# A change to a kernel

A Trainium2 kernel in raw Bass. Each change is traced through the code before it is run; then its result is given, and at the end why.

## The inputs

From the reference program:

~~~python
kernel_name = 'mk_seq_postln_d1_jaxref_r8_e687d2'
_drawn_inputs = setup_inputs
def setup_inputs(seed: int=0):
    np.random.seed(seed)
    _w = jnp.asarray
    def _L0_attn_setup():
        import jax, jax.numpy as jnp
        import numpy as np
        DIM = 128
        HEADS = 16
        HEAD_DIM = DIM // HEADS
        FEAT = 32
        B, N = (4, 512)
        def _elu1(x):
            return jnp.where(x > 0, x + 1.0, jnp.exp(x))
        key = jax.random.key(seed)
        k_x, k_qkv, k_proj, k_wo, k_bo = jax.random.split(key, 5)
        x = jax.random.normal(k_x, (B, N, DIM), dtype=jnp.float32)
        w_qkv = jax.random.normal(k_qkv, (DIM, 3 * DIM), dtype=jnp.float32) * (1.0 / np.sqrt(DIM))
        proj_matrix = jax.random.normal(k_proj, (HEADS, HEAD_DIM, FEAT), dtype=jnp.float32) * (1.0 / np.sqrt(HEAD_DIM))
        w_out = jax.random.normal(k_wo, (DIM, DIM), dtype=jnp.float32) * (1.0 / np.sqrt(DIM))
        b_out = jax.random.normal(k_bo, (DIM,), dtype=jnp.float32) * 0.01
        return {'x': x, 'w_qkv': w_qkv, 'proj_matrix': proj_matrix, 'w_out': w_out, 'b_out': b_out}
    _L0_attn_in = _L0_attn_setup()
    def _L0_ffn_setup():
        import jax, jax.numpy as jnp
        import numpy as np
        B, S, H, F, E = (4, 256, 128, 512, 8)
        key = jax.random.key(seed)
        ks = jax.random.split(key, 8)
        s = 1.0 / np.sqrt(H)
        sf = 1.0 / np.sqrt(F)
        return {'x': jax.random.normal(ks[0], (B, S, H), jnp.float32), 'wr': jax.random.uniform(ks[1], (H, E), jnp.float32, -s, s), 'br': jax.random.uniform(ks[2], (E,), jnp.float32, -s, s), 'w1': jax.random.uniform(ks[3], (E, H, F), jnp.float32, -s, s), 'b1': jax.random.uniform(ks[4], (E, F), jnp.float32, -s, s), 'w2': jax.random.uniform(ks[5], (E, F, H), jnp.float32, -sf, sf), 'b2': jax.random.uniform(ks[6], (E, H), jnp.float32, -sf, sf)}
    _L0_ffn_in = _L0_ffn_setup()
    _d = {'L0_attn_x': _L0_attn_in['x'], 'L0_attn_w_qkv': _L0_attn_in['w_qkv'], 'L0_attn_proj_matrix': _L0_attn_in['proj_matrix'], 'L0_attn_w_out': _L0_attn_in['w_out'], 'L0_attn_b_out': _L0_attn_in['b_out'], 'L0_ffn_wr': _L0_ffn_in['wr'], 'L0_ffn_br': _L0_ffn_in['br'], 'L0_ffn_w1': _L0_ffn_in['w1'], 'L0_ffn_b1': _L0_ffn_in['b1'], 'L0_ffn_w2': _L0_ffn_in['w2'], 'L0_ffn_b2': _L0_ffn_in['b2']}
    _x0 = _d['L0_attn_x']
    _d['L0_attn_x'] = jax.random.normal(jax.random.fold_in(jax.random.key(seed), 1), (4, 1024, 128), dtype=_x0.dtype)
    del _x0
    return _d
def setup_inputs(seed=0):
    import zlib
    import numpy as np
    out = dict(_drawn_inputs(seed))
    spreads = {}
    factors = {'L0_ffn_b1': 3.144}
    for name, (base, spread) in spreads.items():
        noise = np.random.default_rng([zlib.crc32(name.encode()), seed]).standard_normal(out[name].shape)
        drawn = base * np.exp(spread * noise) if base else spread * noise
        out[name] = jnp.asarray(drawn.astype(out[name].dtype))
    for name, factor in factors.items():
        out[name] = (out[name] * factor).astype(out[name].dtype)
    return out
~~~

## The kernel

This version passes the check below. Parts that the changes do not touch are left out, as marked.

~~~python
from contextlib import ExitStack
import concourse.bass as bass
from concourse import mybir
F32 = mybir.dt.float32
F32R = mybir.dt.float32r
BF16 = mybir.dt.bfloat16
I32 = mybir.dt.int32
ALU = mybir.AluOpType
ACT = mybir.ActivationFunctionType
AX = mybir.AxisListType
ENG = mybir.EngineType
P = 128
LN_EPS = 1e-5
DEN_EPS = 1e-8
def build(nc, x, w_qkv, proj, w_out, b_out, wr, br, w1, b1, w2, b2, out):
    B, N, D = x.shape
    H, HD, F = proj.shape
    E, _, FF = w1.shape
# ... lines 19 to 21 left out
    G = T // GT
    NF = H * F
    C = NF // P
    HC = H // C
    CD = HC * HD
    FC = FF // P
    NT = T + E - 1
# ... lines 29 to 37 left out
    with ctx:
        def sb(name, shape, dt=F32):
            return ctx.enter_context(nc.sbuf_tensor(name, shape, dt))
        def sem(name):
            return ctx.enter_context(nc.semaphore(name))
        pair = [ctx.enter_context(nc.psum_tensor(f"pair{i}", [P, 1024], F32)) for i in range(3)]
        bank = [pair[i // 2][:, (i % 2) * 512:(i % 2 + 1) * 512] for i in range(6)]
        bank += [ctx.enter_context(nc.psum_tensor(f"bank{i}", [P, 512], F32)) for i in range(6, 8)]
        ident = sb("ident", [P, P])
        before = sb("before", [P, P], BF16)
# ... lines 48 to 70 left out
        WB = 6
        w1_slot = sb("w1_slot", [P, WB, FF])
        WX = FF + D + FC
        w2_sb = sb("w2_sb", [P, E * WX])
        w2_parts = w2_sb[:, :].rearrange("p (e x) -> p e x", e=E)
        b1_rows = sb("b1_rows", [E * FC, P])
# ... lines 77 to 93 left out
        qfeat = sb("qfeat", [P, 2, C, 512])
# ... lines 95 to 108 left out
        is_top = sb("is_top", [P, GT, E])
        tops_so_far = sb("tops_so_far", [P, GT, E])
        same_tile = sb("same_tile", [P, GT, E])
        onehot = sb("onehot", [P, GT + 1, E], BF16)
        next_row = sb("next_row", [P, E])
        row_of = sb("row_of", [P, GT, E])
        row_pick = sb("row_pick", [P, GT, E])
        dest = sb("dest", [P, XR, GT], I32)
        used_i = sb("used_i", [1, E], I32)
        tiles_i = sb("tiles_i", [1, E], I32)
        tiles_f = sb("tiles_f", [1, E])
        ones_e = sb("ones_e", [1, E])
        first_tiles = sb("first_tiles", [1, E])
        left = sb("left", [1, E])
        kept = sb("kept", [1, E - 1])
        base = sb("base", [1, 1])
        tiles_end = sb("tiles_end", [1, E + 1])
        second_end = sb("second_end", [1, E + 1])
        second_tiles = sb("second_tiles", [1, E])
        both_tiles = sb("both_tiles", [1, E])
        jump = sb("jump", [1, E - 1])
        tile_no = sb("tile_no", [1, NT])
        past = sb("past", [1, NT, E - 1])
        past_jump = sb("past_jump", [1, NT, E - 1])
        t_expert = sb("t_expert", [1, NT])
        t_jump = sb("t_jump", [1, NT])
        t_row = sb("t_row", [1, NT])
        row_tab = sb("row_tab", [1, NT], I32)
        w_tab = sb("w_tab", [1, NT], I32)
        e_tab = sb("e_tab", [1, NT], I32)
        PR = 8
        PC = 3
        NPF = E * CAP // (P * PR * PC)
        assert NPF * P * PR * PC == E * CAP
        pad_rows = sb("pad_rows", [P, PR, RW])
# ... lines 144 to 150 stand in the diff
        rstd3 = sb("rstd3", [P, NT])
        ln_eps = sb("ln_eps", [P, 1])
        log3 = sb("log3", [P, 3])
        inv3 = sb("inv3", [P, 3])
        var_inv = sb("var_inv", [P, 3])
        half_less = sb("half_less", [P, 3])
        bits_half = sb("bits_half", [P, 4], I32)
        guess = sb("guess", [P, 2, 4])
        var_guess = sb("var_guess", [P, 4])
        less_half = sb("less_half", [P, 4])
        w_in = sem("w_in")
        proj_in = sem("proj_in")
        wr_in = sem("wr_in")
        wout_in = sem("wout_in")
        const_in = sem("const_in")
        w1_loaded = [sem(f"w1_loaded{i}") for i in range(WB)]
        b1_in = sem("b1_in")
        b1_turned = sem("b1_turned")
        b1_ready = sem("b1_ready")
        ffn_in = sem("ffn_in")
        zeroed = sem("zeroed")
        ones_ready = sem("ones_ready")
        ident_ready = sem("ident_ready")
        mask_ready = sem("mask_ready")
        pool_consts = sem("pool_consts")
        pads_ready = sem("pads_ready")
        w_turned = sem("w_turned")
        w_turn_kept = sem("w_turn_kept")
        proj_ready = sem("proj_ready")
        w_feat_pre = sem("w_feat_pre")
        w_high = sem("w_high")
        w_low = sem("w_low")
        wr_mean = sem("wr_mean")
        wr_mid_ready = sem("wr_mid_ready")
        wr_high = sem("wr_high")
# ... lines 186 to 235 left out
        row_ready = sem("row_ready")
        pick_ready = sem("pick_ready")
        next_ready = sem("next_ready")
# ... lines 239 to 243 left out
        xs_turned = sem("xs_turned")
        xsT_ready = sem("xsT_ready")
        hid_pre = sem("hid_pre")
        hT_ready = sem("hT_ready")
        y_pre = sem("y_pre")
        yx_ready = sem("yx_ready")
# ... lines 250 to 255 left out
        inv3_ready = sem("inv3_ready")
        root_step = sem("root_step")
        apart_set = sem("apart_set")
        guess_step = sem("guess_step")
        y_ready = sem("y_ready")
        stored = sem("stored")
        TAB_E, TAB_A, TAB_B, TAB_C = 8, 14, 33, 49
        def reach(eng, s, count):
            if not isinstance(count, int) or count > 0:
                eng.wait_ge(s, count)
        def offset(eng, kind, table, t, most, first=TAB_A):
            if t == 0:
                eng.wait_ge(tab_step, first)
            if t == NA:
                eng.wait_ge(tab_step, TAB_B)
            if t == NB:
                eng.wait_ge(tab_step, TAB_C)
            return nc.values_load(table[0:1, t:t + 1], engines=(kind,), min_val=0, max_val=most,
                                  skip_runtime_bounds_check_because="made on the chip from counts that add up")
        def product(out, weights, moving, spans, start=True):
            for w, m in ((0, 0), (0, 1), (1, 0)):
                for to, of in spans:
                    last = nc.tensor.matmul(out[:, to], weights[:, w, :], moving[:, m, of], start=(start and w + m == 0), stop=(w == 1))
            return last
        HALF = NF // 2
        UT, UB = T // 2, TB // 2
        def pair_sums(u):
            return u - (u + 1) // UB if u > 0 else 0
        def summed(u):
            return u % UB < UB - 1
        kv_spans = [(slice(0, HALF), slice(0, HALF)), (slice(512, 512 + HALF + D + E), slice(HALF, NF + D + E))]
        keys = [pair[i][:, :].rearrange("p (a f) -> p a f", a=2)[:, :, 0:HALF] for i in range(3)]
        values = [pair[i][:, 512 + HALF:512 + HALF + D + E] for i in range(3)]
        kvT_part = [pair[i][:, HALF:512] for i in range(3)]
        kv_bank, xT_bank = bank[6], bank[7]
# ... lines 291 to 303 stand in the diff
        BATCHES = [range(0, 6), range(29, 32), range(32, 34), range(34, 37)]
        ROOTS = [range(t, t + 4) for t in range(6, 26, 4)] + [range(26, 29)]
        ROOT_OF = {t: n for n, tiles in enumerate(ROOTS) for t in tiles}
        ROOT_STEPS = 12
        ROOT_FROM = {tiles[-1] + 1 + i: (n, 4 * i) for n, tiles in enumerate(ROOTS) for i in range(ROOT_STEPS // 4)}
        ALONE = BATCHES[-1][-1] + 1
        assert ALONE == NT - 2
        LAST_OF = {tiles[-1]: j for j, tiles in enumerate(BATCHES)}
        BATCH_OF = {t: j for j, tiles in enumerate(BATCHES) for t in tiles}
        LAST_ROWS = len(BATCHES[-1])
        MOST_ROWS = max(len(tiles) for tiles in BATCHES)
        NORMALISED_IN = {s: (s - 6,) for s in range(6, 28)}
        NORMALISED_IN |= {28: (22, 23), 29: (24,), 30: (25,), 31: (26,), 32: (27, 28), 33: (29, 30), 34: (31,), 35: (32, 33)}
        POWER_BEFORE = {27: 1, 30: 2, 34: 3}
        assert MOST_ROWS <= 6
        assert sorted(t for tiles in NORMALISED_IN.values() for t in tiles) == list(range(ALONE - LAST_ROWS))
        assert all(BATCHES[BATCH_OF[t]][-1] <= s if t in BATCH_OF else ROOTS[ROOT_OF[t]][-1] + 3 <= s
                   for s, tiles in NORMALISED_IN.items() for t in tiles)
        def row_slot(t):
            return xs[:, t, :] if t < XS else xs_more[:, t - XS, :]
        block = ctx.enter_context(nc.Block(no_gpsimd_drain=True))
        @block.sync
        def _(sp):
            def load_x(g):
                sp.dma_start(x_all[:, g * GT:(g + 1) * GT, :], x_groups[g]).then_inc(x_loaded[g], 16)
            sp.dma_start(wqkv_sb[:, :], w_qkv).then_inc(w_in, 16)
            sp.dma_start(proj_sb[:, :], proj.rearrange("h d f -> (h d) f")).then_inc(proj_in, 16)
            sp.dma_start(wr_sb[:, :], wr).then_inc(wr_in, 16)
            load_x(0)
            sp.dma_start(wout_sb[:, 0:D], w_out).then_inc(wout_in, 16)
            sp.dma_start(bout_col[:, :], b_out.rearrange("(d a) -> d a", a=1)).then_inc(wout_in, 16)
            sp.dma_start(b1_rows[:, :], b1.rearrange("e (c p) -> (e c) p", p=P)).then_inc(b1_in, 16)
            load_x(1)
            sp.dma_start(bout_sb[:, :], b_out.rearrange("(a d) -> a d", a=1).to_broadcast([P, D])).then_inc(const_in, 16)
            sp.dma_start(br_sb[:, :], br.rearrange("(a d) -> a d", a=1).to_broadcast([P, E])).then_inc(const_in, 16)
# ... lines 339 to 347 left out
            for c in range(FC):
# ... lines 349 to 352 left out
            def load_rows(t):
                reach(sp, xs_turned, t - XS + 1)
                at = offset(sp, ENG.SP, row_tab, t, E * CAP - P)
                sp.dma_start(row_slot(t), sorted_rows[bass.ds(at, P), :]).then_inc(xs_loaded[t % XS], 16)
            def load_weights(t):
                reach(sp, hid_pre, t - WB + 1)
                at = offset(sp, ENG.SP, e_tab, t, (E - 1) * FF, TAB_E)
                sp.dma_start(w1_slot[:, t % WB, :], w1_pieces[bass.ds(at, FF), :].rearrange("(p c) d -> p (c d)", c=FC)
                             ).then_inc(w1_loaded[t % WB], 16)
# ... lines 362 to 367 left out
            for t in range(4, WB):
# ... lines 369 to 371 left out
            for t in range(WB, NA + 2):
# ... lines 373 to 391 left out
        def _(pool):
# ... lines 393 to 395 left out
            g_.memset(ident[:, :], 1.0).then_inc(zeroed, 1)
# ... lines 397 to 403 left out
            g_.affine_select(out=ident[:, :], in_=ident[:, :], compare_op=ALU.is_equal, fill=0.0, base=0,
# ... lines 405 to 437 left out
            def residual_base(g):
                tiles = slice(g * GT, (g + 1) * GT)
                pool.wait_ge(x_turned, (g + 1) * GT)
                g_.tensor_tensor(x_all[:, tiles, :], x_all[:, tiles, :],
                                 bout_sb[:, :].unsqueeze(1).to_broadcast([P, GT, D]), ALU.add).then_inc(xb_done, 1)
            def score_base(g):
# ... lines 444 to 447 left out
                g_.tensor_tensor(x_score[:, tiles, :], vals[:, at:at + GT, D:D + E],
                                 bout_score[:, :].unsqueeze(1).to_broadcast([P, GT, E]), ALU.add).then_inc(xw_ready, 1)
            def inverse_deviation(g):
                par = g % 2
                pool.wait_ge(ve_ready, g + 1)
                reach(pool, x1_ready, GT * (g - 1))
# ... lines 454 to 486 left out
            def keep_apart():
                reach(pool, apart_set, kept[0])
                g_.memset(apart[:, :], 0.0).then_inc(apart_set, 1)
                kept[0] += 1
            def store(t):
                pool.wait_ge(y_ready, t + 1)
                g_.indirect_dma_start(out=out_rows, out_offset=bass.IndirectOffsetOnAxis(ap=row_slot(t)[:, D:D + 1].bitcast(I32), axis=0),
                                      in_=row_slot(t)[:, 0:D], in_offset=None, bounds_check=last_token,
                                      oob_is_err=False).then_inc(stored, 16)
            def pair_sum(u):
                n = pair_sums(u)
                pool.wait_ge(k_done, 2 * u + 2)
                reach(pool, ksum_added, n - 1)
                at = 2 * u % KB
                g_.tensor_tensor(ksum[:, n % 2, :], kfeat[:, at, :], kfeat[:, at + 1, :], ALU.add).then_inc(ksum_ready, 1)
# ... lines 502 to 529 left out
        def _(pe):
            mm = nc.tensor.matmul
            def keep_awake(n):
                for _ in range(n):
                    mm(bank[5][:, :], ones_bf[:, :], share[:, :].to_broadcast([P, 512]), start=True, stop=True)
# ... lines 535 to 538 left out
            for i in range(2):
                nc.tensor.transpose(bank[0][:, i * P:(i + 1) * P], wqkv_sb[:, i * D:(i + 1) * D], ident[:, :]).then_inc(w_turned, 1)
# ... lines 541 to 543 left out
            def feature_weights(i, out):
                mm(out, wT[:, i, :], proj_diag[:, :, :].rearrange("p h f -> p (h f)"), start=True, stop=True).then_inc(w_feat_pre, 1)
            feature_weights(1, bank[2][:, :])
            pe.wait_ge(wr_in, 16)
            mm(bank[3][:, 0:E], mean_of[:, :], wr_sb[:, :], start=True, stop=True).then_inc(wr_mean, 1)
            def turn_group(g):
                pe.wait_ge(x_loaded[g], 16)
                reach(pe, xT_low, g)
                for i in range(GT):
                    nc.tensor.transpose(xT_bank[:, i * P:(i + 1) * P], x_all[:, g * GT + i, :], ident[:, :]).then_inc(x_turned, 1)
            def keys_values(t):
# ... lines 555 to 561 left out
                reach(pe, k_done, t - 2)
                reach(pe, v_ready, t - 2)
# ... lines 564 to 567 left out
            def add_to(a, weights, feats, start, stop):
                for k in range(C):
                    heads = slice(k * CD, (k + 1) * CD)
                    last = mm(kv_bank[heads, a * P:(a + 1) * P], weights(heads), feats[:, k * P:(k + 1) * P],
                              start=start, stop=stop, skip_group_check=True)
                return last
            def add_kv(t):
# ... lines 575 to 577 left out
                if t % TB == 0:
                    reach(pe, kvT_kept, b)
# ... lines 580 to 586 left out
            def turn_kv(b):
                pe.wait_ge(kvT_kept, b + 1)
                pe.wait_ge(k_done, min((b + 1) * TB + 2, T))
                for a in range(2):
                    last = nc.tensor.transpose(kvT_part[kvT_pair(b)][:, a * P:(a + 1) * P], kvT[:, a * P:(a + 1) * P], ident[:, :])
                last.then_inc(kvT_turned, 1)
            def other_weights():
                feature_weights(0, bank[5][:, :])
                pe.wait_ge(wout_in, 16 * 2)
                nc.tensor.transpose(bank[4][:, 0:P], wout_sb[:, 0:D], ident[:, :]).then_inc(wout_turned, 1)
                pe.wait_ge(b1_in, 16)
                nc.tensor.transpose(bank[6][:, 0:E * FC], b1_rows[:, :], ident[0:E * FC, 0:E * FC]).then_inc(b1_turned, 1)
            def score_weights():
                pe.wait_ge(woutT_ready, 1)
                pe.wait_ge(wr_mid_ready, 1)
                mm(bank[4][:, P:P + E], woutT[:, :], wr_mid[:, :], start=True, stop=True)
                mm(bank[4][:, P + E:P + 2 * E], bout_col[:, :].to_broadcast([P, P]), wr_mid[:, :], start=True, stop=True).then_inc(wout_pre, 1)
            def q_chunk(g, k):
                n = g * C + k
                reach(pe, q_done, n - QB + 1)
# ... lines 607 to 609 left out
                mm(q_bank[n % QB][:, :], ones_bf[:, :], share[:, :].to_broadcast([P, 512]), start=True, stop=False)
# ... lines 611 to 636 left out
            def attend_half(g, a, out, done):
                b = g * GT // TB
                for k in range(C):
                    heads = slice(k * CD, (k + 1) * CD)
                    at = (b * 2 + a) * D + k * CD
                    last = mm(out[heads, :], kv_diag[:, at:at + CD], qfeat[:, g % 2, k, :], start=True, stop=True, skip_group_check=True)
                last.then_inc(done, 1)
            def denominators(g):
                pe.wait_ge(q_done, C * (g + 1))
                pe.wait_ge(kv_kept, B)
                reach(pe, newton_ready, g)
                attend_half(g, 1, den_bank, den_pre)
            def numerators(g):
                reach(pe, attnT_ready, g)
                attend_half(g, 0, num_bank, attn_pre)
            def stay_awake(n, out):
                for _ in range(n):
                    mm(out, ones_bf[:, :], share[:, :].to_broadcast([P, 512]), start=True, stop=True)
            def project(g):
                pe.wait_ge(attnT_ready, g + 1)
                reach(pe, res_ready, g)
                reach(pe, mid_ready, g)
                for i in range(GT):
                    last = mm(o_tiles[:, i // 2, i % 2, :], attnT[:, g % 2, i * P:(i + 1) * P], wout_sb[:, :],
                              start=True, stop=True)
                last.then_inc(out_pre, 1)
            def ranks(g):
                pe.wait_ge(onehot_ready, g + 1)
                reach(pe, next_ready, g)
                reach(pe, row_ready, g)
                if g < G - 3:
                    pe.wait_ge(mid_ready, g + 2)
                mm(rank_slots(g), before[:, :], onehot[:, :, :].rearrange("p i e -> p (i e)"), start=True, stop=False)
                for i in range(GT):
                    last = mm(rank_slots(g)[:, (i + 1) * E:(GT + 1) * E], ones_bf[:, :],
                              onehot[:, i:i + 1, :].to_broadcast([P, GT - i, E]), start=False, stop=(i == GT - 1))
                last.then_inc(rank_pre, 1)
            def group_step(s):
                if 0 < s < G:
                    q_chunk(s, 0)
                    q_chunk(s, 1)
                    q_chunk(s, 2)
                if 0 <= s - 2 < G:
                    project(s - 2)
                if 0 <= s - 1 < G:
                    denominators(s - 1)
                    numerators(s - 1)
                if s < G:
                    q_chunk(s, 3)
                if 0 <= s - 3 < G:
                    ranks(s - 3)
            w_at = {}
            def weights_of(t):
                w_at[t] = offset(pe, ENG.PE, w_tab, t, (E - 1) * WX)
                if t == 0:
# ... lines 692 to 705 stand in the diff
                if t == 0:
                    pe.wait_ge(attnT_ready, G)
                if t == 2:
                    pe.wait_ge(res_ready, G)
                    pe.wait_ge(mid_ready, G)
# ... lines 711 to 725 stand in the diff
            pe.wait_ge(q_done, C * (G - 1) + 2)
            stay_awake(3, bank[0])
            denominators(G - 1)
            stay_awake(3, bank[0])
            project(G - 2)
            numerators(G - 1)
            turn(0)
            weights_of(0)
            stay_awake(2, bank[2])
            turn(1)
            weights_of(1)
            up(0)
            up(1)
            turn(2)
            weights_of(2)
            project(G - 1)
            down(0)
            ranks(G - 3)
            up(2)
            turn(3)
            weights_of(3)
            down(1)
            up(3)
            turn(4)
            weights_of(4)
            down(2)
            ranks(G - 2)
            for s in range(3, 7):
                up(s + 1)
                turn(s + 2)
                weights_of(s + 2)
                down(s)
            ranks(G - 1)
            for s in range(7, NT):
                tile_step(s)
        @block.scalar
        def _(act):
            a_ = nc.scalar
            a_.preload_act_table_set("natural_log_exp_and_others")
            act.wait_ge(w_turned, 2)
            a_.copy(wT[:, :, :].rearrange("p a b -> p (a b)"), bank[0][:, 0:2 * P]).then_inc(w_turn_kept, 1)
            act.wait_ge(ident_ready, 1)
            a_.copy(wkv_part[:, 0, NF:NF + D], wqkv_sb[:, 2 * D:3 * D]).then_inc(w_high, 1)
            def high_weights(part, of):
                a_.copy(part[:, 0, 0:NF], of).then_inc(w_high, 1)
            act.wait_ge(w_feat_pre, 1)
            high_weights(wkv_part, bank[2][:, :])
            def keep_xT(g):
                act.wait_ge(x_turned, (g + 1) * GT)
                a_.copy(xT_all[:, 0, g * 512:(g + 1) * 512], xT_bank[:, :]).then_inc(xT_high, 1)
            def exp_keys(t):
                act.wait_ge(kv_pre, t + 1)
                reach(act, k_done, t - 2)
                e = kexp[:, t % 3, :].rearrange("p (a f) -> p a f", a=2)
                if t % 2:
                    a_.activation(e, keys[t % 3], ACT.Relu, bias=zero[:, :], scale=-1.0).then_inc(k_neg, 1)
                    act.wait_ge(k_neg, t // 2 + 1)
                    a_.activation(kexp[:, t % 3, :], kexp[:, t % 3, :], ACT.Exp, bias=zero[:, :], scale=-1.0).then_inc(k_exp, 1)
                else:
                    a_.activation(e, keys[t % 3], ACT.Exp).then_inc(k_exp, 1)
            def keep_values(t):
# ... lines 787 to 789 left out
                a_.copy(vals[:, t % VB, :], values[t % 3]).then_inc(v_ready, 1)
            def keep_kvT(b):
                act.wait_ge(kv_added, (b + 1) * TB)
                reach(act, kvT_turned, b)
                a_.copy(kvT[:, :], kv_bank[:, 0:2 * P]).then_inc(kvT_kept, 1)
            def exp_q(g, k):
                n = g * C + k
                act.wait_ge(q_pre, n + 1)
                reach(act, q_done, n - QB + 1)
                if n in (0, 2, 3):
                    act.wait_ge(k_done, (T - 2, 0, T - 1, T)[n])
                a_.activation(qexp[:, (n + 2) % QB, :], q_bank[n % QB][:, :], ACT.Exp, bias=minus_one[:, :]).then_inc(q_exp, 1)
            keep_xT(0)
            act.wait_ge(w_feat_pre, 2)
            high_weights(wq_part, bank[5][:, :])
            act.wait_ge(wout_turned, 1)
            a_.copy(woutT[:, :], bank[4][:, 0:P]).then_inc(woutT_ready, 1)
            for u in range(UT + 2):
                if u == UT + 1:
                    exp_q(0, 0)
                    exp_q(0, 1)
                if u > UB and u % UB == 1:
                    keep_kvT(u // UB - 1)
                if 0 <= u < UT:
                    for t in (2 * u, 2 * u + 1):
                        exp_keys(t)
                        keep_values(t)
                if u % 2 == 0 and u // 2 + 1 < G:
                    keep_xT(u // 2 + 1)
            def inverse(g):
                act.wait_ge(den_pre, g + 1)
                reach(act, rden_ready, g - 1)
                a_.activation(den_inv[:, g % 2, :], den_bank[:, :], ACT.Ln, bias=den_eps[:, :]).then_inc(log_ready, 1)
                act.wait_ge(log_ready, g + 1)
                a_.activation(den_inv[:, g % 2, :], den_inv[:, g % 2, :], ACT.Exp, bias=zero[:, :], scale=-1.0).then_inc(inv_ready, 1)
            def layer_norm(g, tiles=range(GT)):
                par = g % 2
                act.wait_ge(shift_ready, g + 1)
                act.wait_ge(number_ready, g + 1)
                for i in tiles:
                    a_.activation(x1[:, g % XR, i, 0:D], res[:, par, i, :], ACT.Identity,
                                  bias=shift[:, par, i:i + 1], scale=rstd[:, par, i:i + 1]).then_inc(x1_ready, 1)
            def group_step(s):
                if 0 < s < G:
                    exp_q(s, 0)
                    exp_q(s, 1)
                if s < G:
                    exp_q(s, 2)
                if 0 <= s - 3 < G:
                    layer_norm(s - 3)
                if 0 <= s - 1 < G:
                    inverse(s - 1)
                if s < G:
                    exp_q(s, 3)
# ... lines 844 to 866 stand in the diff
            a_.preload_act_table_set("gelu_and_others")
            keep_rows(0)
            keep_rows(1)
            gelu(0)
            keep_rows(2)
            layer_norm(G - 3, (0, 1))
            gelu(1)
            keep_rows(3)
            layer_norm(G - 3, (2, 3))
            gelu(2)
            keep_rows(4)
            gelu(3)
            layer_norm(G - 2, (0,))
            for s in range(3, 10):
                tile_step(s)
                layer_norm(G - 2 + (s - 2) // GT, ((s - 2) % GT,))
            for s in range(10, NT):
                tile_step(s)
            a_.preload_act_table_set("natural_log_exp_and_others")
            def inverse_deviation(n, tiles):
                at = slice(tiles[0] - ALONE, tiles[-1] + 1 - ALONE)
                act.wait_ge(mv3_ready, tiles[-1] + 1)
                a_.activation(log3[:, at], mv3[:, tiles[0]:tiles[-1] + 1, 1], ACT.Ln, bias=ln_eps[:, :]).then_inc(log3_ready, 1)
                act.wait_ge(log3_ready, n + 1)
                a_.activation(inv3[:, at], log3[:, at], ACT.Exp, bias=zero[:, :], scale=-0.5).then_inc(inv3_ready, 1)
            inverse_deviation(0, (NT - 2,))
            inverse_deviation(1, (NT - 1,))
        @block.vector
        def _(dve):
            v = nc.vector
            dve.wait_ge(mask_ready, 1)
            dve.wait_ge(proj_in, 16)
            v.tensor_tensor(proj_diag[:, :, :], proj_sb[:, :].unsqueeze(1).to_broadcast([P, H, F]),
                            head_mask[:, :].unsqueeze(2).to_broadcast([P, H, F]), ALU.mult).then_inc(proj_ready, 1)
            dve.wait_ge(w_high, 1)
# ... lines 902 to 906 left out
            low_weights(wkv_part, bank[2][:, :])
            dve.wait_ge(wr_mean, 1)
            v.tensor_tensor(wr_mid[:, :], wr_sb[:, :], bank[3][:, 0:E], ALU.subtract).then_inc(wr_mid_ready, 1)
# ... lines 910 to 919 left out
            def features(t):
# ... lines 921 to 928 left out
                reach(dve, kv_added, t - KB + 1)
# ... lines 930 to 932 left out
                if t % 2:
                    v.scalar_tensor_tensor(f, k, 0.0, e, ALU.max, ALU.add).then_inc(k_done, 1)
                else:
                    v.scalar_tensor_tensor(f, k, 1.0, e, ALU.add, ALU.max).then_inc(k_done, 1)
# ... lines 937 to 942 left out
            low_weights(wq_part, bank[5][:, :])
            dve.wait_ge(b1_turned, 1)
            v.tensor_copy(w2_parts[:, :, FF + D:WX], bank[6][:, 0:E * FC].rearrange("p (e c) -> p e c", e=E)).then_inc(b1_ready, 1)
            dve.wait_ge(wout_pre, 1)
            v.tensor_copy(wout_sb[:, D:D + E], bank[4][:, P:P + E]).then_inc(wout_ready, 1)
            v.tensor_copy(bout_score[:, :], bank[4][:, P + E:P + 2 * E]).then_inc(wout_ready, 1)
# ... lines 949 to 956 left out
            def q_features(g, k):
                n = g * C + k
                dve.wait_ge(q_exp, n + 1)
                reach(dve, attn_pre, g - 1)
                v.scalar_tensor_tensor(qfeat[:, g % 2, k, :], q_bank[n % QB][:, :], 1.0, qexp[:, (n + 2) % QB, :],
# ... lines 962 to 965 left out
            def newton_first(g):
                dve.wait_ge(inv_ready, g + 1)
                v.scalar_tensor_tensor(newton[:, :], den_bank[:, :], DEN_EPS, den_inv[:, g % 2, :],
                                       ALU.add, ALU.mult).then_inc(newton_ready, 1)
# ... lines 970 to 973 left out
            def normalise(g):
                dve.wait_ge(rden_ready, g + 1)
                dve.wait_ge(attn_pre, g + 1)
                reach(dve, out_pre, g - 1)
                v.scalar_tensor_tensor(attnT[:, g % 2, :], num_bank[:, :], -1.0, newton[:, :],
                                       ALU.mult, ALU.mult).then_inc(attnT_ready, 1)
            def add_x(g):
                dve.wait_ge(out_pre, g + 1)
                dve.wait_ge(xb_done, g + 1)
                reach(dve, x1_ready, GT * (g - 1))
                v.tensor_tensor(res[:, g % 2, :, :].rearrange("p (a i) d -> p a i d", a=2), o_tiles[:, :, :, 0:D],
                                x_all[:, g * GT:(g + 1) * GT, :].rearrange("p (a i) d -> p a i d", a=2), ALU.add).then_inc(res_ready, 1)
            def add_x_score(g):
                dve.wait_ge(xw_ready, g + 1)
                v.tensor_tensor(mid_score[:, g % 2, :, :].rearrange("p (a i) d -> p a i d", a=2), o_tiles[:, :, :, D:D + E],
                                x_score[:, g * GT:(g + 1) * GT, :].rearrange("p (a i) d -> p a i d", a=2),
                                ALU.add).then_inc(mid_ready, 1)
# ... lines 991 to 996 left out
            def add_epsilon(g):
                dve.wait_ge(mv_ready, GT * (g + 1))
                v.tensor_scalar(var_eps[:, g % 2, :], mean_var[:, g % 2, :, 1], LN_EPS, None, ALU.add).then_inc(ve_ready, 1)
            def shift_of(g):
                par = g % 2
                dve.wait_ge(rstd_ready, g + 1)
                reach(dve, x1_ready, GT * (g - 1))
# ... lines 1004 to 1011 left out
            def bias_scores(g):
                dve.wait_ge(scaled_ready, g + 1)
                v.tensor_tensor(score[:, :, :], scaled[:, :, :],
                                br_sb[:, :].unsqueeze(1).to_broadcast([P, GT, E]), ALU.add).then_inc(score_ready, 1)
# ... lines 1016 to 1022 left out
            def count_best(g):
                dve.wait_ge(is_top_ready, g + 1)
                v.tensor_tensor_scan(tops_so_far[:, :, :].rearrange("p i e -> p (i e)"),
                                     same_tile[:, :, :].rearrange("p i e -> p (i e)"),
                                     is_top[:, :, :].rearrange("p i e -> p (i e)"), 0.0, ALU.mult, ALU.add).then_inc(tops_counted, 1)
            def choose(g):
                dve.wait_ge(tops_counted, g + 1)
                reach(dve, rank_pre, g)
# ... lines 1031 to 1034 left out
            def row_numbers(g):
                dve.wait_ge(rank_pre, g + 1)
                reach(dve, next_ready, g)
                v.tensor_tensor(row_of[:, :, :], counts(g)[:, 0:GT, :], next_row[:, :].unsqueeze(1).to_broadcast([P, GT, E]),
                                ALU.add).then_inc(row_ready, 1)
            def next_rows(g):
                dve.wait_ge(row_ready, g + 1)
                v.tensor_tensor(next_row[:, :], counts(g)[:, GT, :], next_row[:, :], ALU.add).then_inc(next_ready, 1)
            def pick_rows(g):
                v.tensor_tensor(row_pick[:, :, :], row_of[:, :, :], onehot[:, 0:GT, :], ALU.mult).then_inc(pick_ready, 1)
            def rows(g):
# ... lines 1046 to 1049 left out
                with nc.allow_low_precision(reason="row numbers are exact integers"):
                    v.tensor_reduce(dest[:, ring, :], row_pick[:, :, :], AX.X, ALU.add).then_inc(dest_ready, 1)
# ... lines 1052 to 1094 left out
                if route:
                    next_rows(s - 3)
                    pick_rows(s - 3)
            done = [0]
            def tab():
                if done[0]:
                    dve.wait_ge(tab_step, done[0])
                done[0] += 1
                return v
            def used_rows(start):
                tab().tensor_tensor(used_i[:, :], next_row[0:1, :], start[0:1, :], ALU.subtract).then_inc(tab_step, 1)
            def used_tiles():
                tab().tensor_scalar(tiles_i[:, :], used_i[:, :], P.bit_length() - 1, None, ALU.arith_shift_right).then_inc(tab_step, 1)
            def tiles_as_floats():
                tab().tensor_copy(tiles_f[:, :], tiles_i[:, :]).then_inc(tab_step, 1)
            def ends_passed(ends, tiles, n):
                tab().tensor_tensor(past[:, tiles, :], tile_no[:, tiles].unsqueeze(2).to_broadcast([1, n, E - 1]),
                                    ends[:, 1:E].unsqueeze(1).to_broadcast([1, n, E - 1]), ALU.is_ge).then_inc(tab_step, 1)
            def experts_of(tiles):
                tab().tensor_reduce(t_expert[:, tiles], past[:, tiles, :], AX.X, ALU.add).then_inc(tab_step, 1)
            def jumps_of(tiles, n):
                tab().tensor_tensor(past_jump[:, tiles, :], past[:, tiles, :],
                                    jump[:, :].unsqueeze(1).to_broadcast([1, n, E - 1]), ALU.mult).then_inc(tab_step, 1)
            def sum_jumps(tiles):
                tab().tensor_reduce(t_jump[:, tiles], past_jump[:, tiles, :], AX.X, ALU.add).then_inc(tab_step, 1)
            def first_weights_of(tiles):
                tab().tensor_scalar(e_tab[:, tiles], t_expert[:, tiles], float(FF), None, ALU.mult).then_inc(tab_step, 1)
            def offsets_of(tiles):
                tab().tensor_scalar(w_tab[:, tiles], t_expert[:, tiles], float(WX), None, ALU.mult).then_inc(tab_step, 1)
            w_at = {}
            def add_bias(t):
                row = row_slot(t)[:, 0:D]
                dve.wait_ge(xs_turned, t + 1)
                v.tensor_tensor(row, row, w2_sb[:, bass.ds(w_at[t] + FF, D)], ALU.add).then_inc(xb3_ready, 1)
            def add_row(t):
                row = row_slot(t)[:, 0:D]
                dve.wait_ge(xb3_ready, t + 1)
                dve.wait_ge(y_pre, t + 1)
                v.tensor_tensor(row, y_bank[t % 4][:, 0:D], row, ALU.add).then_inc(yx_ready, 1)
            def row_statistics(t):
                dve.wait_ge(yx_ready, t + 1)
                v.bn_stats(stats3[:, :], row_slot(t)[:, 0:D]).then_inc(stats3_ready, 1)
            def row_moments(t):
                dve.wait_ge(stats3_ready, t + 1)
                v.bn_aggr(mv3[:, t, :], stats3[:, :]).then_inc(mv3_ready, 1)
            def add_row_epsilon(t):
                tiles = BATCHES[LAST_OF[t]]
                at = slice(tiles[0], t + 1)
                dve.wait_ge(mv3_ready, t + 1)
                v.tensor_scalar(ve3[:, at], mv3[:, at, 1], LN_EPS, None, ALU.add).then_inc(ve3_ready, 1)
            def root(n, i):
                count = len(ROOTS[n])
                at = slice(ROOTS[n][0], ROOTS[n][-1] + 1)
                first = guess[:, 0, 0:count]
                now = guess[:, (i - 3) // 3 % 2, 0:count]
                better = guess[:, ((i - 3) // 3 + 1) % 2, 0:count] if i < ROOT_STEPS - 1 else rstd3[:, at]
                halved, scaled_guess, less = bits_half[:, 0:count], var_guess[:, 0:count], less_half[:, 0:count]
                reach(dve, guess_step, ROOT_STEPS * n + i)
                if i == 0:
                    dve.wait_ge(mv3_ready, ROOTS[n][-1] + 1)
                    op = v.tensor_scalar(ve3[:, at], mv3[:, at, 1], LN_EPS, None, ALU.add)
                elif i == 1:
                    op = v.tensor_scalar(halved, ve3[:, at].bitcast(I32), 1, None, ALU.arith_shift_right)
                elif i == 2:
                    op = v.tensor_scalar(first.bitcast(I32), halved, -1.0, float(0x5F3759DF), ALU.mult, ALU.add)
                elif i % 3 == 0:
                    op = v.tensor_tensor(scaled_guess, ve3[:, at], now, ALU.mult)
                elif i % 3 == 1:
                    op = v.scalar_tensor_tensor(less, scaled_guess, -0.5, now, ALU.mult, ALU.mult)
                else:
                    op = v.scalar_tensor_tensor(better, less, 1.5, now, ALU.add, ALU.mult)
                op.then_inc(guess_step, 1)
            def normalise_tile(t):
                row = row_slot(t)[:, 0:D]
                if t in ROOT_OF:
                    dve.wait_ge(guess_step, ROOT_STEPS * (ROOT_OF[t] + 1))
                else:
                    dve.wait_ge(rstd3_ready, BATCH_OF[t] + 1)
                v.tensor_scalar(row, row, mv3[:, t, 0:1], rstd3[:, t:t + 1], ALU.subtract, ALU.mult).then_inc(y_ready, 1)
# ... lines 1174 to 1176 left out
            def weights_of(t):
                if t == 0:
                    dve.wait_ge(ffn_in, 16 * (FC + 1))
                if t < NT:
                    w_at[t] = offset(dve, ENG.DVE, w_tab, t, (E - 1) * WX)
# ... lines 1182 to 1185 left out
            def tile_step(s):
                weights_of(s + 2)
# ... lines 1188 to 1211 left out
            tab().tensor_tensor_scan(tiles_end[:, 1:E + 1], ones_e[:, :], tiles_f[:, :], 0.0, ALU.mult, ALU.add).then_inc(tab_step, 1)
# ... lines 1213 to 1228 left out
            tab().tensor_scalar(jump[:, :], first_tiles[:, 0:E - 1], -float(P), float(CAP), ALU.mult, ALU.add).then_inc(tab_step, 1)
# ... lines 1230 to 1235 left out
            tab().scalar_tensor_tensor(row_tab[:, first], tile_no[:, first], float(P), t_jump[:, first], ALU.mult, ALU.add
# ... lines 1237 to 1270 left out
            weights_of(0)
            add_bias(0)
            weights_of(1)
# ... lines 1274 to 1288 left out
            tab().tensor_tensor_scan(second_end[:, 1:E + 1], ones_e[:, :], left[:, :], float(NA), ALU.mult, ALU.add).then_inc(tab_step, 1)
# ... lines 1290 to 1299 left out
            tab().tensor_tensor(both_tiles[:, :], first_tiles[:, :], second_tiles[:, :], ALU.add).then_inc(tab_step, 1)
# ... lines 1301 to 1305 left out
            tab().tensor_scalar(jump[:, :], kept[:, :], -float(P), float(CAP), ALU.mult, ALU.add).then_inc(tab_step, 1)
# ... lines 1307 to 1311 left out
            tab().tensor_scalar(base[:, :], first_tiles[:, 0:1], -float(NA), float(P), ALU.add, ALU.mult).then_inc(tab_step, 1)
            row_moments(0)
            tab().scalar_tensor_tensor(t_row[:, second], tile_no[:, second], float(P), t_jump[:, second], ALU.mult, ALU.add
                                       ).then_inc(tab_step, 1)
            add_row(1)
            tab().tensor_scalar(row_tab[:, second], t_row[:, second], base[:, :], None, ALU.add).then_inc(tab_step, 1)
# ... lines 1318 to 1324 left out
            weights_of(2)
# ... lines 1326 to 1331 left out
            weights_of(3)
# ... lines 1333 to 1342 left out
            weights_of(4)
# ... lines 1344 to 1349 left out
            weights_of(5)
# ... lines 1351 to 1355 left out
            weights_of(6)
            add_bias(6)
            weights_of(7)
# ... lines 1359 to 1371 left out
            weights_of(8)
            add_row(7)
            tab().tensor_tensor_scan(tiles_end[:, 1:E + 1], ones_e[:, :], left[:, :], float(NB), ALU.mult, ALU.add).then_inc(tab_step, 1)
# ... lines 1375 to 1377 left out
            tab().tensor_scalar(jump[:, :], kept[:, :], -float(P), float(CAP), ALU.mult, ALU.add).then_inc(tab_step, 1)
# ... lines 1379 to 1382 left out
            weights_of(9)
# ... lines 1384 to 1386 left out
            tab().tensor_scalar(base[:, :], both_tiles[:, 0:1], -float(NB), float(P), ALU.add, ALU.mult).then_inc(tab_step, 1)
            row_statistics(8)
            tab().scalar_tensor_tensor(t_row[:, rest], tile_no[:, rest], float(P), t_jump[:, rest], ALU.mult, ALU.add
                                       ).then_inc(tab_step, 1)
            row_moments(8)
            tab().tensor_scalar(row_tab[:, rest], t_row[:, rest], base[:, :], next_row[0:1, E - 1:E], ALU.add, ALU.min
# ... lines 1393 to 1398 left out
            weights_of(10)
            for s in range(9, ALONE):
                tile_step(s)
            def root_first(n, tiles):
                dve.wait_ge(inv3_ready, n + 1)
                at = slice(tiles[0] - ALONE, tiles[-1] + 1 - ALONE)
                v.scalar_tensor_tensor(var_inv[:, at], mv3[:, tiles[0]:tiles[-1] + 1, 1], LN_EPS, inv3[:, at],
                                       ALU.add, ALU.mult).then_inc(root_step, 1)
# ... lines 1407 to 1410 left out
            def root_third(n, tiles):
                dve.wait_ge(root_step, 3 * n + 2)
                at = slice(tiles[0] - ALONE, tiles[-1] + 1 - ALONE)
                v.scalar_tensor_tensor(rstd3[:, tiles[0]:tiles[-1] + 1], half_less[:, at], 1.5, inv3[:, at],
                                       ALU.add, ALU.mult).then_inc(root_step, 1)
            def normalise_alone(t, n):
                row = row_slot(t)[:, 0:D]
                dve.wait_ge(root_step, 3 * n + 3)
                v.tensor_scalar(row, row, mv3[:, t, 0:1], rstd3[:, t:t + 1], ALU.subtract, ALU.mult).then_inc(y_ready, 1)
            last = BATCHES[-1]
            add_row(NT - 2)
            normalise_tile(last[0])
# ... lines 1423 to 1425 left out
            normalise_tile(last[1])
            normalise_tile(last[2])
# ... lines 1428 to 1460 left out
~~~

## The check

Each version is built for the chip and then run in the instruction-level simulator with its race detector on. The run must end, and the outputs must be finite and agree with the reference within bounds. A version can fail by a data race, a semaphore race, a deadlock, NaN or inf, wrong values, a read of memory that it has not written, or a refusal by the build. The simulator fills memory that was never written with NaN and refuses most reads of bytes that still belong to an earlier tile.

## Change 1, to the kernel above

~~~diff
--- before.py
+++ after.py
@@ -144,7 +144,7 @@
         XS = 13
         xs = sb("xs", [P, XS, RW])
         xs_more = x_all[:, :, :].rearrange("p t d -> p (t d)")[:, 0:(NT - XS) * RW].rearrange("p (t w) -> p t w", w=RW)
-        xsT = sb("xsT", [P, 2, P])
+        xsT = sb("xsT", [P, 3, P])
         stats3 = sb("stats3", [P, 6])
         mv3 = sb("mv3", [P, NT, 2])
         ve3 = sb("ve3", [P, NT])
@@ -291,13 +291,19 @@
         def kvT_pair(b):
             return ((b + 1) * TB + 4) % 3 if b < B - 1 else 2
         kexp = qexp
-        hT = qfeat[:, 0, 2:4, :]
+        hT = qfeat[:, 0, 1:4, :]
         q_bank = [bank[7], bank[0], bank[1], bank[2]]
         num_bank, den_bank = bank[3], bank[6]
         o_tiles = pair[2][:, :].rearrange("p (a f) -> p a f", a=2)[:, :, 0:2 * (D + E)].rearrange("p a (i f) -> p a i f", i=2)
         def rank_slots(g):
             return bank[5 if g < G - 3 else 7][:, 384:384 + (GT + 1) * E]
-        xs_bank, h_bank, y_bank = bank[0], [bank[1], bank[2]], [bank[3], bank[6], bank[4], bank[5]]
+        xs_bank, h_bank, y_bank = bank[0], [bank[1], bank[2], bank[7]], [bank[3], bank[6], bank[4], bank[5]]
+        TWO_FROM = 8
+        THREE_BANKS = TWO_FROM + 2
+        def hid(t):
+            return h_bank[t % 2] if t < THREE_BANKS else h_bank[(t - THREE_BANKS + 2) % 3]
+        def turned(t):
+            return xs_bank[:, t % 2 * P:(t % 2 + 1) * P]
         GA, GB = 4, 6
         NA, NB = [-((E * (P - 1) - g * GT * P) // P) for g in (GA, GB)]
         assert NA < XS < NB < NT and (NT - XS) * RW <= T * D and (NB - XS) * RW <= 2 * GT * D
@@ -692,14 +698,17 @@
                     pe.wait_ge(ffn_in, 16 * (FC + 1))
             def turn(t):
                 pe.wait_ge(xs_loaded[t % XS], 16 * (t // XS + 1))
-                reach(pe, xsT_ready, t)
-                nc.tensor.transpose(xs_bank[:, 0:P], row_slot(t)[:, 0:D], ident[:, :]).then_inc(xs_turned, 1)
+                reach(pe, xsT_ready, t - 1)
+                nc.tensor.transpose(turned(t), row_slot(t)[:, 0:D], ident[:, :]).then_inc(xs_turned, 1)
             def up(t):
                 pe.wait_ge(xsT_ready, t + 1)
                 pe.wait_ge(w1_loaded[t % WB], 16 * (t // WB + 1))
-                reach(pe, hT_ready, FC * (t - 1))
+                reach(pe, hT_ready, FC * (t - 1 if t < THREE_BANKS else t - 2))
+                if t == THREE_BANKS:
+                    pe.wait_ge(row_ready, G)
+                    pe.wait_ge(next_ready, G)
                 for k in range(FC):
-                    last = mm(h_bank[t % 2][:, k * P:(k + 1) * P], w1_slot[:, t % WB, k * P:(k + 1) * P], xsT[:, t % 2, :],
+                    last = mm(hid(t)[:, k * P:(k + 1) * P], w1_slot[:, t % WB, k * P:(k + 1) * P], xsT[:, t % 3, :],
                               start=True, stop=True)
                 last.then_inc(hid_pre, 1)
             def down(t):
@@ -711,15 +720,20 @@
                 reach(pe, yx_ready, t - 3)
                 for k in range(FC):
                     pe.wait_ge(hT_ready, FC * t + k + 1)
-                    last = mm(y_bank[t % 4][:, 0:D], hT[:, t % 2, k * P:(k + 1) * P],
+                    last = mm(y_bank[t % 4][:, 0:D], hT[:, t % 3, k * P:(k + 1) * P],
                               w2_sb[:, bass.ds(w_at[t] + k * D, D)], start=(k == 0), stop=(k == FC - 1))
                 last.then_inc(y_pre, 1)
             def tile_step(s):
-                if s + 2 < NT:
+                if s <= TWO_FROM:
                     turn(s + 2)
                     weights_of(s + 2)
-                if s + 1 < NT:
                     up(s + 1)
+                if s >= TWO_FROM:
+                    if s + 3 < NT:
+                        turn(s + 3)
+                        weights_of(s + 3)
+                    if s + 2 < NT:
+                        up(s + 2)
                 down(s)
             for s in range(G):
                 group_step(s)
@@ -844,23 +858,27 @@
             w_at = {}
             def keep_rows(t):
                 act.wait_ge(xs_turned, t + 1)
-                reach(act, hid_pre, t - 1)
-                a_.copy(xsT[:, t % 2, :], xs_bank[:, 0:P]).then_inc(xsT_ready, 1)
+                reach(act, hid_pre, t - 2)
+                a_.copy(xsT[:, t % 3, :], turned(t)).then_inc(xsT_ready, 1)
                 w_at[t] = offset(act, ENG.Activation, w_tab, t, (E - 1) * WX)
             def gelu(t):
                 if t == 0:
                     act.wait_ge(b1_ready, 1)
                     act.wait_ge(attn_pre, G)
-                reach(act, y_pre, t - 1)
+                reach(act, y_pre, t - 2)
                 act.wait_ge(hid_pre, t + 1)
                 for k in range(FC):
-                    a_.activation(hT[:, t % 2, k * P:(k + 1) * P], h_bank[t % 2][:, k * P:(k + 1) * P], ACT.Gelu,
+                    a_.activation(hT[:, t % 3, k * P:(k + 1) * P], hid(t)[:, k * P:(k + 1) * P], ACT.Gelu,
                                   bias=w2_sb[:, bass.ds(w_at[t] + (FF + D + k), 1)]).then_inc(hT_ready, 1)
             def tile_step(s):
-                if s + 2 < NT:
+                if s <= TWO_FROM:
                     keep_rows(s + 2)
-                if s + 1 < NT:
                     gelu(s + 1)
+                if s >= TWO_FROM:
+                    if s + 3 < NT:
+                        keep_rows(s + 3)
+                    if s + 2 < NT:
+                        gelu(s + 2)
             for s in range(G):
                 group_step(s)
             inverse(G - 1)
~~~

### Trace

1. The hunks, in order.
 - `xsT` grows from 2 to 3 slots of [P, 128] F32, 512 bytes more per partition.
 - `hT` becomes `qfeat[:, 0, 1:4, :]`. `h_bank` gains `bank[7]`. New `TWO_FROM = 8`, `THREE_BANKS = 10`, `hid(t)`, and `turned(t)`, which is one of two 128-column pieces of `bank[0]`.
 - PE `turn` waits `xsT_ready` at t - 1 in place of t and writes `turned(t)`. `up` has new `hT_ready` counts, and waits on `row_ready` and `next_ready` at t = 10.
 - PE `down` reads `hT[:, t % 3]`. `tile_step` runs one tile further ahead from s = 8.
 - ACT `keep_rows` waits `hid_pre` at t - 2, `gelu` waits `y_pre` at t - 2, slots go modulo 3, and the step order changes the same way.

2. Constants: T = 32, GT = 4, G = 8, FC = 4, FF = 512, NT = 39. NA = -((1016 - 2048)//128) = 9 and NB = -((1016 - 3072)//128) = 17.

3. `xsT` slots. `keep_rows(3)` writes slot 0, last read by `up(0)`; it waits `hid_pre` >= 1. At t = 20 it waits 18, which covers `up(17)`, the last reader of slot 2. At t = 38 it waits 36, so `up(35)` is done. Each slot is written by its own `keep_rows` before `up(t)`, which waits `xsT_ready` t + 1. This closes.

4. `hT` slots. Does chunk 1 of `qfeat` parity 0 still have readers? It is read by `attend_half` for even groups, the last being group 6. `gelu(0)` waits `attn_pre` >= G, and numerators of group 7 follow those reads in PE order. Slot reuse: `gelu(3)` waits `y_pre` 1, so `down(0)` is done; `gelu(10)` waits 8, so `down(7)` is done; `gelu(38)` waits 36, so `down(35)` is done. Chunks hold 512 elements, equal to FF. Closed.

5. `hid(t)`. t = 8 gives bank 1, 9 bank 2, 10 bank 7, 11 bank 1, 12 bank 2, 13 bank 7, and t = 38 gives (38 - 8) % 3 = 0, bank 1. `up(11)` waits `hT_ready` 36, so `gelu(8)` is done. `up(12)` waits 40, so `gelu(9)` is done. `up(38)` waits 144, so `gelu(35)`, also in bank 1 since 27 % 3 = 0, is done. Before t = 10 the old count stays with two banks. Bank 7 also holds the rank counts of groups 5 to 7; `row_numbers` and `next_rows` read them, and `up(10)` waits for both at 8. These whole-bank handovers are ordered.

6. Can the new order cycle? PE step 8 is turn 10, up 9, turn 11, up 10, down 8. ACT step 8 is keep 10, gelu 9, keep 11, gelu 10. `up(10)` needs `row_ready` 8; `ranks(G - 1)` stands before step 7 on PE. DVE needs the final `next_row` for the third table, whose `tiles_end` scan follows `add_row(7)`, which needs only `down(7)`, already issued. The exact place of `row_numbers(7)` is in left-out lines. `gelu(10)` needs `y_pre` 8, also `down(7)`. `turn(17)` falls in step 14, and TAB_C needs rows around tile 8, well behind. Last trips: s = 35 turns 38, s = 36 does up 38, s = 37 and 38 only `down`. No cycle appears in the printed lines.

7. `turn` and `keep_rows`, by bytes. `turn(2)` writes columns 0:128 and waits `xsT_ready` >= 1, so `keep_rows(0)` is done. `turn(11)` writes 128:256 and waits 10, so `keep_rows(9)` is done. No byte is overwritten early.

8. By bank: can PE write bank 0 while ACT reads it? `turn(0)` increments `xs_turned` to 1 and releases `keep_rows(0)`, which reads bank 0 columns 0:128. PE then issues `weights_of(0)`, two fillers into bank 2, and `turn(1)` with `reach(pe, xsT_ready, 0)`, which emits no wait. `turn(1)` writes bank 0 columns 128:256 on the same 128 partitions. Its other wait, `xs_loaded[1]`, comes from SP and does not follow `keep_rows(0)`. The old count was `xsT_ready` >= 1, which ordered exactly this pair.

9. Does some other wait order the pair later? Middle trip: before `turn(11)` PE has passed `up(9)`, waiting `xsT_ready` 10, and `down(7)`, waiting `hT_ready` 32. `keep_rows(10)` stands on ACT before `gelu(9)` and makes `xsT_ready` 11, which neither implies. So its read of columns 0:128 is unordered with `turn(11)`. In steady state, `turn(s + 3)` follows `up(s + 1)`, which waits for `keep_rows(s + 1)`, and `down(s - 1)`; `keep_rows(s + 2)` is unordered again. For the last, `turn(38)` waits 37 and `keep_rows(37)`, the 38th, stays open.

10. Do disjoint columns excuse this? The Trainium skill, "PSUM — Partial Sum Buffer", states that two engines on one bank and quadrant at once raise `PSUM_COLLISION`, disjoint columns included, with wrong data for colliding readers. The copy covers all four quadrants and so does the transpose. The surrounding code orders by bank too: `ranks(g)` below G - 3 waits `mid_ready` g + 2 although its columns start at 384 and `o_tiles` ends at 272; `turn_kv` waits `k_done` before writing a part of a pair bank whose columns no keys use. The suspicion stands.

11. Remaining places: `y_bank` is unchanged. `w1_slot` reuse waits `hid_pre` t - 5, and `up(10)` needs only `hid_pre` 5 for its load. The new matmul operands keep their dtypes and widths, and `turned(t)` is F32 PSUM of 128 columns inside one bank.

12. Weighing: values, slots and waits on bytes are right, and no hang or build fault shows. The one fault is the shared bank 0, with an unordered ACT read and PE write from the pair `keep_rows(0)` / `turn(1)` onward. It is met at the start of the tile phase, before any output could be compared, so the forecast is a bank conflict reported as a data race. The remaining doubt is whether the two accesses are judged by bank or only by bytes.

Verdict before the run: it fails with a data race (chance of passing: 12 in 100).

### Result

The version failed with a data race.

~~~text
PsumBankConflict: PSUM bank conflict (core 0): PE WRITE(pair0) and the earlier Activation READ(pair0) both use PSUM bank 0, partitions 0-31, and nothing orders them: the earlier instruction is Activation instruction #166 and engine PE is only synchronized with Activation instructions through #163.
Prior Instruction I-4400 : ACT TensorCopy wait:S[xs_turned]>=1 out=[dt.float32@xsT_set:[[384, 128], [1, 128]]] in=[dt.float32@pair0_set:[[1024, 128], [1, 128]]]  update:S[xsT_ready]++1
Current Instruction I-2250 :  PE Matmult wait:S[xs_loaded1]>=16 out=[dt.float32@pair0_set+128:[[1024, 128], [1, 128]]] in=[dt.float32@ident_set:[[128, 128], [1, 128]], dt.float32@xs_set+132:[[1716, 128], [1, 128]]] start_tensor_calc=True stop_tensor_calc=True is_transpose=True tile_size=(128, 128) tile_position=(0, 0)  update:S[xs_turned]++1
~~~

## Trying a fix

Steps 8 and 9 already found this fault: Activation's read of `pair0` is `keep_rows(0)`, and PE's write at `pair0_set+128` is `turn(1)`, left without an Activation wait by `reach(pe, xsT_ready, t - 1)`. With all eight banks used, `turn(t)` must follow `keep_rows(t - 1)`, hence count t.

~~~diff
--- before.py
+++ after.py
@@ -699,5 +699,5 @@
             def turn(t):
                 pe.wait_ge(xs_loaded[t % XS], 16 * (t // XS + 1))
-                reach(pe, xsT_ready, t - 1)
+                reach(pe, xsT_ready, t)
                 nc.tensor.transpose(turned(t), row_slot(t)[:, 0:D], ident[:, :]).then_inc(xs_turned, 1)
             def up(t):
~~~

Count t puts every `turn(t)` after `keep_rows(t - 1)`, and `xs_turned` orders the reverse direction. No cycle appears: `turn(11)` needs `keep_rows(10)`, which stands before `gelu(9)` and needs only `turn(10)` and `hid_pre` 8. Three slots, three hidden banks and the longer lead remain. The main risk is a second fault hidden later: a left-out use of bank 7 or `qfeat` chunk 1, or a load order on SP. Chance of passing: 84 in 100.

The patched version passed the check.

The run passed, so it confirms that the bank 0 conflict is gone and that no second fault, the feared one in left-out lines included, shows on these inputs; it was not run on a chip. The patch cures the fault, but gives up the overlap of `turn(t)` with `keep_rows(t - 1)`, so the second column piece of `turned(t)` frees no wait. The "must" in the cause holds while both pieces stay in `bank[0]`.

## Why change 1 failed

The deciding rule, from the message and the Trainium skill's "PSUM — Partial Sum Buffer", is that two engines sharing a bank and quadrant must be ordered, whichever columns they touch. Before the change, `reach(pe, xsT_ready, t)` in `turn` supplied that order for every tile. By the skill page, accesses that overlap in time on a chip raise a collision error, and the reader mostly gets wrong data.

The trace in hindsight. The trace's verdict was right. Step 8 decided it, step 10 supplied the bank rule, and the result settles the doubt in step 12 whether bank or bytes count. Step 12 is false in "from the pair `keep_rows(0)` / `turn(1)` onward": turns 2 to 8 each follow `up(t - 1)`, which waits `xsT_ready` t, so the copy of tile t - 1 is done. By the printed waits the gap reopens at `turn(9)`, which in `tile_step(7)` precedes `up(8)`, and stays, as step 9 found for `turn(11)` and `turn(38)`. Step 6 rested partly on left-out lines for `row_numbers(7)`; the patched version keeps that order and ran to its end, so the lack of a cycle is borne out in the simulator.

To carry over. When a change splits one PSUM bank into column pieces and loosens a wait between two of TensorE, ScalarE and VectorE that access it, check the order per bank and quadrant, not only per byte, for the first pair and for each place where the loop order changes.
